# A change to a kernel

A Trainium2 kernel in Tile for eight cores. Each change is traced through the code before it is run; then its result is given, and at the end why.

## The inputs

From the reference program:

~~~python
kernel_name = 'mk_conv_attn_hybrid_d2_conv_nchw768_r2_1fb899'
~~~

The reference program's inputs, by name, type and shape, before any split over the cores:

~~~text
x: bfloat16 [8, 384, 32, 32]
L0_conv_conv_w: bfloat16 [384, 412]
L0_conv_conv_b: bfloat16 [384]
L1_attn_Wq: bfloat16 [384, 384]
L1_attn_Wk: bfloat16 [384, 384]
L1_attn_Wv: bfloat16 [384, 384]
L1_attn_Wo: bfloat16 [384, 384]
L1_attn_bo: bfloat16 [384]
L1_ffn_in_weight: bfloat16 [1536, 384]
L1_ffn_in_bias: bfloat16 [1536]
L1_ffn_out_weight: bfloat16 [1536, 384]
~~~

## The kernel

This version passes the check below.

~~~python
from contextlib import ExitStack
from concourse import mybir
import concourse.bass as bass
from concourse.libnrt import (
    PhysicalAddress,
    get_dma_mask_from_physical,
    logical_to_physical_core_id,
)
BF = mybir.dt.bfloat16
F32 = mybir.dt.float32
ALU = mybir.AluOpType
AF = mybir.ActivationFunctionType
AX = mybir.AxisListType
ET = mybir.EngineType
N = 1024
C = 384
NH = 12
HID = 1536
SCALE = 32 ** (-0.5)
QW = 256
LIMIT = 60.0
SENDS = [(0, 512), (512, 256), (768, 256)]
PIECES = [(ci, j) for ci in range(3) for j in range(3)]
def input_shard_spec():
    return {"x": (("core_a", "core_b", "hbm"), None, None, None)}
def _ap(view, offset, dims):
    return bass.AP(view.tensor, view.offset + offset, [list(view.ap[0])] + dims)
def kernel(tc, ins, outs):
    nc = tc.nc
    out = outs[0]
    pid = nc.sync.partition_id()
    x = ins["x"].rearrange("o (j p) h w -> (o p) j (h w)", p=128)
    V, S, G, PE, SP = nc.vector, nc.scalar, nc.gpsimd, nc.tensor, nc.sync
    with (
        tc.sbuf_pool(name="const", bufs=1) as cp,
        tc.sbuf_pool(name="acts", bufs=1) as ap_,
        tc.sbuf_pool(name="work", bufs=2) as wp,
        tc.sbuf_pool(name="pT", bufs=8) as pp,
        tc.psum_pool(name="ring", bufs=3) as rp,
        tc.psum_pool(name="acc", bufs=1) as accp,
        ExitStack() as es,
    ):
        def ring(dt=F32, name="ring"):
            return rp.tile([128, 2, 512 if dt == F32 else 1024], dt, name=name, tag="ring")
        tail = [False]
        strips = [False]
        def mm(o, lhsT, rhs, start, stop):
            if not strips[0]:
                PE.matmul(o, lhsT=lhsT, rhs=rhs, start=start, stop=stop)
                return
            for h in range(4):
                PE.matmul(o[32 * h:32 * h + 32], lhsT=lhsT[:, 32 * h:32 * h + 32], rhs=rhs, start=start, stop=stop,
                          tile_position=(0, 32 * h))
        def bank(tag, dt=F32):
            if tail[0] and tag == "fb":
                return ring(dt, "tb")[:, 0, :]
            return accp.tile([128, 512 if dt == F32 else 1024], dt, name=tag, tag=tag)
        pro = ExitStack()
        scr = pro.enter_context(tc.sbuf_pool(name="scr", bufs=1))
        S.preload_act_table_set("natural_log_exp_and_others")
        xs = scr.tile([128, 3, N], BF, name="xs")
        SP.dma_start(out=xs[:, 0], in_=x[:, 0])
        S.dma_start(out=xs[:, 1], in_=x[:, 1])
        SP.dma_start(out=xs[:, 2], in_=x[:, 2])
        wc_nat = scr.tile([128, 3, C + 28], BF, name="wc_nat")
        SP.dma_start(out=wc_nat[:], in_=ins["L0_conv_conv_w"].rearrange("(m p) c -> p m c", p=128))
        w_nat = {}
        for nm in ("Wq", "Wk", "Wv"):
            w_nat[nm] = scr.tile([128, 3, C], BF, name=f"{nm}_nat")
            SP.dma_start(out=w_nat[nm][:], in_=ins[f"L1_attn_{nm}"].rearrange("(m p) c -> p m c", p=128))
        bias_nat = cp.tile([18, 128], BF, name="bias_nat")
        SP.dma_start(out=bias_nat[0:3], in_=ins["L0_conv_conv_b"].rearrange("(m p) -> m p", p=128))
        SP.dma_start(out=bias_nat[3:6], in_=ins["L1_attn_bo"].rearrange("(m p) -> m p", p=128))
        SP.dma_start(out=bias_nat[6:18], in_=ins["L1_ffn_in_bias"].rearrange("(m p) -> m p", p=128))
        idf = cp.tile([128, 128], F32, name="idf")
        G.memset(idf[:], 0.0)
        G.affine_select(out=idf[:], in_=idf[:], pattern=[[-1, 128]], compare_op=ALU.not_equal,
                        fill=1.0, base=0, channel_multiplier=1)
        ident = cp.tile([128, 128], BF, name="ident")
        G.tensor_copy(out=ident[:], in_=idf[:])
        gind = scr.tile([128, 3, 32], F32, name="gind")
        G.memset(gind[:], 1.0 / 12)
        for j in range(3):
            G.affine_select(out=gind[:, j], in_=gind[:, j], pattern=[[-12, 32]], compare_op=ALU.is_ge,
                            fill=0.0, base=128 * j, channel_multiplier=1)
            G.affine_select(out=gind[:, j], in_=gind[:, j], pattern=[[12, 32]], compare_op=ALU.is_ge,
                            fill=0.0, base=11 - 128 * j, channel_multiplier=-1)
        gindT = scr.tile([32, C], F32, name="gindT")
        G.memset(gindT[:], 1.0)
        G.affine_select(out=gindT[:], in_=gindT[:], pattern=[[1, C]], compare_op=ALU.is_ge,
                        fill=0.0, base=0, channel_multiplier=-12)
        G.affine_select(out=gindT[:], in_=gindT[:], pattern=[[-1, C]], compare_op=ALU.is_ge,
                        fill=0.0, base=11, channel_multiplier=12)
        onef = cp.tile([128, 128], F32, name="onef")
        G.memset(onef[:], 1.0)
        regs = {}
        mean_w = cp.tile([128, 128], BF, name="mean_w")
        G.memset(mean_w[:], 1.0 / C)
        ones_w = cp.tile([128, 128], BF, name="ones_w")
        G.memset(ones_w[:], 1.0)
        mask = cp.tile([128, 32], BF, name="mask")
        maskf = cp.tile([128, 32], F32, name="maskf")
        G.memset(maskf[:], 0.0)
        for q in range(4):
            G.affine_select(out=maskf[:], in_=maskf[:], pattern=[[-1, 32]], compare_op=ALU.not_equal,
                            fill=1.0, base=-32 * q, channel_multiplier=1)
        G.tensor_copy(out=mask[:], in_=maskf[:])
        hself = cp.tile([128, 4], F32, name="hself")
        G.memset(hself[:], 1.0)
        G.affine_select(out=hself[:], in_=hself[:], pattern=[[-32, 4]], compare_op=ALU.is_ge, fill=0.0, base=0, channel_multiplier=1)
        G.affine_select(out=hself[:], in_=hself[:], pattern=[[32, 4]], compare_op=ALU.is_ge, fill=0.0, base=31, channel_multiplier=-1)
        hsel = cp.tile([128, 4], BF, name="hsel")
        G.tensor_copy(out=hsel[:], in_=hself[:])
        fpad = scr.tile([128, 3, 38, 38], BF, name="fpad")
        G.memset(fpad[:, :, 0:3, :], 0.0)
        G.memset(fpad[:, :, 35:38, :], 0.0)
        G.memset(fpad[:, :, 3:35, 0:3], 0.0)
        G.memset(fpad[:, :, 3:35, 35:38], 0.0)
        invf = scr.tile([13, 104 + N + 104], BF, name="invf")
        G.memset(invf[:, 104 + N:], 0.0)
        corrP = scr.tile([13, 104 + N], BF, name="corrP")
        G.memset(corrP[:, 0:104], 0.0)
        def transpose_w_pe(src):
            pt = ring(BF, "ptw")
            for m in range(3):
                for j in range(3):
                    col = (j % 2) * C + m * 128
                    PE.transpose(pt[:, j // 2, col:col + 128], src[:, m, j * 128:(j + 1) * 128], ident[:])
            return pt
        def ptw_a(dst, pt, cpy):
            cpy(out=dst[:, 0:2, :], in_=pt[:, 0, 0:2 * C].rearrange("p (j c) -> p j c", j=2))
        def ptw_b(dst, pt, cpy):
            cpy(out=dst[:, 2, :], in_=pt[:, 1, 0:C])
        def row_sums(w, m, rs):
            junk = wp.tile([128, C], BF, name="junk", tag="junk")
            S.activation(out=junk[:], in_=w[:, m, :], func=AF.Copy, scale=-1.0 / C, accum_out=rs[:, m:m + 1])
        ms = es.enter_context(tc.manual_schedule(engines={ET.PE, ET.Activation, ET.DVE}))
        st = wp.tile([128, 3, 2, 6], F32, name="st")
        mv = wp.tile([128, 3, 2], F32, name="mv")
        for j in (0, 2):
            for hh in range(2):
                V.bn_stats(out=st[:, j, hh, :], in_=xs[:, j, hh * 512:(hh + 1) * 512])
            V.bn_aggr(out=mv[:, j, :], in_=st[:, j].rearrange("p a b -> p (a b)"))
        f2 = scr.tile([128, 3, N], BF, name="f2")
        S.activation(out=f2[:, 0], in_=xs[:, 1], func=AF.Square, scale=1.0 / 32, accum_out=mv[:, 1, 1:2])
        S.activation(out=f2[:, 1], in_=xs[:, 1], func=AF.Copy, scale=1.0 / 1024, accum_out=mv[:, 1, 0:1])
        sq = wp.tile([128, 2], F32, name="sq")
        m02 = mv[:, 0:3:2, :]
        V.tensor_mul(out=sq[:], in0=m02[:, :, 0], in1=m02[:, :, 0])
        V.tensor_add(out=m02[:, :, 1], in0=m02[:, :, 1], in1=sq[:])
        wcT = scr.tile([128, 3, C], BF, name="wcT")
        ptw = transpose_w_pe(wc_nat)
        pg = bank("fb")
        for j in (1, 0, 2):
            PE.matmul(pg[0:32, 0:2], lhsT=gind[:, j, :], rhs=mv[:, j, :], start=(j == 1), stop=(j == 2))
        rsum = {}
        for nm in ("Wq", "Wk", "Wv"):
            rsum[nm] = cp.tile([128, 3], F32, name=f"rs{nm}")
        def center_w(nm):
            for m in range(3):
                G.tensor_scalar(out=w_nat[nm][:, m, :], in0=w_nat[nm][:, m, :], scalar1=rsum[nm][:, m:m + 1], scalar2=1.0,
                                op0=ALU.add, op1=ALU.mult)
        gs = wp.tile([32, 4], F32, name="gs")
        V.tensor_copy(out=gs[:, 0:2], in_=pg[0:32, 0:2])
        V.tensor_mul(out=gs[:, 2:3], in0=gs[:, 0:1], in1=gs[:, 0:1])
        V.scalar_tensor_tensor(out=gs[:, 2:3], in0=gs[:, 1:2], scalar=1e-5, in1=gs[:, 2:3], op0=ALU.add, op1=ALU.subtract)
        ptw_b(wcT, ptw, V.tensor_copy)
        for m in range(2):
            row_sums(w_nat["Wq"], m, rsum["Wq"])
        S.activation(out=gs[:, 3:4], in_=gs[:, 2:3], func=AF.Ln)
        ab = wp.tile([32, 2], F32, name="ab")
        S.activation(out=ab[:, 0:1], in_=gs[:, 3:4], func=AF.Exp, scale=-0.5)
        V.scalar_tensor_tensor(out=ab[:, 1:2], in0=gs[:, 0:1], scalar=-1.0, in1=ab[:, 0:1], op0=ALU.mult, op1=ALU.mult)
        row_sums(w_nat["Wq"], 2, rsum["Wq"])
        for m in range(3):
            row_sums(w_nat["Wk"], m, rsum["Wk"])
        ptw_a(wcT, ptw, V.tensor_copy)
        center_w("Wq")
        wT = {nm: cp.tile([128, 3, C], BF, name=f"{nm}T") for nm in ("Wq", "Wk", "Wv")}
        center_w("Wk")
        pg2 = bank("pvden")
        for j in range(3):
            PE.matmul(pg2[:, 2 * j:2 * j + 2], lhsT=gindT[:, j * 128:(j + 1) * 128], rhs=ab[:], start=True, stop=True)
        abc = wp.tile([128, 3, 2], F32, name="abc")
        V.tensor_copy(out=abc[:], in_=pg2[:, 0:6].rearrange("p (j t) -> p j t", t=2))
        biasT = cp.tile([128, 18], F32, name="biasT")
        pb = bank("fb", BF)
        PE.transpose(pb[:, 0:18], bias_nat[:], ident[0:18, 0:18])
        S.copy(out=biasT[:], in_=pb[:, 0:18])
        fin = fpad[:, :, 3:35, 3:35]
        for j in range(3):
            V.tensor_scalar(out=fin[:, j], in0=xs[:, j].rearrange("p (r c) -> p r c", c=32), scalar1=abc[:, j, 0:1],
                            scalar2=abc[:, j, 1:2], op0=ALU.mult, op1=ALU.add)
        wcP = scr.tile([128, 3, 128], BF, name="wcP")
        G.memset(wcP[:], 0.0)
        wpv, wnv = wcP[:], wc_nat[:]
        for jj, kk in enumerate((2, 1, 0, 4, 5, 6, 3)):
            G.tensor_copy(out=_ap(wpv, jj, [[128, 3], [32, 4]]), in_=_ap(wnv, C + kk, [[C + 28, 3], [7, 4]]))
        sh = scr.tile([13, 4, 4, 32], BF, name="sh")
        G.memset(sh[:], 0.0)
        shv, idv = sh[:], ident[0:13, :]
        G.tensor_copy(out=_ap(shv, 0, [[129, 3], [32, 3]]), in_=_ap(idv, 0, [[1, 3], [3, 3]]))
        G.tensor_copy(out=_ap(shv, 96, [[129, 3]]), in_=_ap(idv, 10, [[1, 3]]))
        G.tensor_copy(out=_ap(shv, 387, [[32, 3], [1, 3]]), in_=_ap(idv, 0, [[3, 3], [1, 3]]))
        G.tensor_copy(out=_ap(shv, 483, [[1, 3]]), in_=_ap(idv, 10, [[1, 3]]))
        G.tensor_copy(out=_ap(shv, 390, [[32, 4]]), in_=_ap(idv, 9, [[0, 4]]))
        S.activation(out=f2[:, 0], in_=xs[:, 0], func=AF.Square, scale=abc[:, 0, 0:1], bias=abc[:, 0, 1:2])
        ptq = transpose_w_pe(w_nat["Wq"])
        ptw_a(wT["Wq"], ptq, S.copy)
        ptw_b(wT["Wq"], ptq, S.copy)
        for j in (1, 2):
            V.tensor_mul(out=f2[:, j].rearrange("p (r c) -> p r c", c=32), in0=fin[:, j], in1=fin[:, j])
        gsb = scr.tile([128, 8, 152], BF, name="gsb")
        dg = scr.tile([128, 8, 13, 32], BF, name="dg")
        t16 = scr.tile([128, 8, 13, 16], BF, name="t16")
        t8 = scr.tile([128, 8, 13, 8], BF, name="t8")
        t4 = scr.tile([128, 8, 13, 4], BF, name="t4")
        tp = scr.tile([128, 8, 13, 2], BF, name="tp")
        mk = mask[:]
        STEPS = (33, 32, 31, 1)
        def gram(bb):
            pgm = ring(F32, "pgm")
            b0 = 2 * bb
            for b2 in range(2):
                for j in range(3):
                    for q in range(4):
                        r = 4 * (b0 + b2) + q
                        PE.matmul(pgm[32 * q:32 * q + 32, b2, 0:152], lhsT=fpad[:, j, 3 + r, 3:35],
                                  rhs=fpad[:, j, r + 3:r + 7, :].rearrange("p a b -> p (a b)"),
                                  start=(j == 0), stop=(j == 2), tile_position=(0, 32 * q))
            S.copy(out=gsb[:, b0:b0 + 2, :], in_=pgm[:, :, 0:152])
        def pick(b0, nb):
            gv = gsb[:, b0:b0 + nb]
            for r0, n, off, step in ((0, 3, 42, 39), (3, 3, 41, 38), (6, 3, 40, 37), (9, 4, 3, 1)):
                V.tensor_mul(out=dg[:, b0:b0 + nb, r0:r0 + n, :], in0=_ap(gv, off, [[152, nb], [step, n], [1, 32]]),
                             in1=_ap(mk, 0, [[0, nb], [0, n], [1, 32]]))
        def tree(b0, nb):
            src = dg
            for w, dst in ((16, t16), (8, t8), (4, t4), (2, tp)):
                V.tensor_add(out=dst[:, b0:b0 + nb], in0=src[:, b0:b0 + nb, :, 0:w], in1=src[:, b0:b0 + nb, :, w:2 * w])
                src = dst
        lnt = scr.tile([13, N], F32, name="lnt")
        invs = scr.tile([13, N], BF, name="invs")
        gram(0)
        pb2 = bank("fb", BF)
        for m in range(3):
            PE.transpose(pb2[:, m * 128:(m + 1) * 128], wcP[:, m, :], ident[:])
        gram(1)
        wccT = scr.tile([128, C], BF, name="wccT")
        S.copy(out=wccT[:], in_=pb2[:, 0:C])
        pick(0, 2)
        pn = ring(F32, "pn")
        for hh in range(2):
            hs = slice(hh * 512, (hh + 1) * 512)
            for j in range(3):
                PE.matmul(pn[0:13, hh, :], lhsT=ones_w[:, 0:13], rhs=f2[:, j, hh * 512:(hh + 1) * 512], start=(j == 0), stop=(j == 2))
            V.tensor_scalar_max(out=lnt[:, hs], in0=pn[0:13, hh, :], scalar1=1e-24)
            if hh == 0:
                for m in range(2):
                    row_sums(w_nat["Wv"], m, rsum["Wv"])
                gram(2)
                pick(2, 2)
            S.activation(out=lnt[:, hs], in_=lnt[:, hs], func=AF.Ln)
            S.activation(out=invf[:, 104 + hh * 512:104 + (hh + 1) * 512], in_=lnt[:, hs], func=AF.Exp, scale=-0.5)
            if hh == 0:
                gram(3)
        tree(0, 4)
        pick(4, 4)
        tree(4, 4)
        iv = invf[0:1, :]
        for fam, (r0, n, k0, E) in enumerate(((0, 3, 1, SP), (3, 3, 1, SP), (6, 3, 1, S), (9, 4, 0, G))):
            step = STEPS[fam]
            E.dma_start(out=invs[r0:r0 + n, :],
                        in_=bass.AP(iv.tensor, iv.offset + 104 + k0 * step, [list(iv.ap[0]), [step, n], [1, N]]))
        row_sums(w_nat["Wv"], 2, rsum["Wv"])
        center_w("Wv")
        ptk = transpose_w_pe(w_nat["Wk"])
        ptw_a(wT["Wk"], ptk, S.copy)
        ptw_b(wT["Wk"], ptk, S.copy)
        wo_nat = cp.tile([128, 3, C], BF, name="Wo_nat")
        SP.dma_start(out=wo_nat[:], in_=ins["L1_attn_Wo"].rearrange("(m p) c -> p m c", p=128))
        win_nat = cp.tile([128, 12, C], BF, name="win_nat")
        SP.dma_start(out=win_nat[:], in_=ins["L1_ffn_in_weight"].rearrange("(m p) c -> p m c", p=128))
        wout = cp.tile([128, 12, C], BF, name="wout")
        SP.dma_start(out=wout[:], in_=ins["L1_ffn_out_weight"].rearrange("(m p) c -> p m c", p=128))
        t = ap_.tile([128, 3, N], BF, name="t")
        pcA, pcB, pcC = ring(F32, "pcA"), ring(F32, "pcB"), ring(F32, "pcC")
        pcv = {(0, 0): pcA[:, 0, :], (1, 0): pcA[:, 1, :], (0, 1): pcB[:, 0, :], (1, 1): pcB[:, 1, :],
               (2, 0): pcC[:, 0, :], (2, 1): pcC[:, 1, :]}
        def conv_f(m, hh):
            for j in range(3):
                PE.matmul(pcv[m, hh], lhsT=wcT[:, j, m * 128:(m + 1) * 128],
                          rhs=fpad[:, j, 3 + 16 * hh:19 + 16 * hh, 3:35], start=(j == 0), stop=False)
            if m == 2:
                PE.matmul(pcv[m, hh], lhsT=ident[:], rhs=xs[:, m, hh * 512:(hh + 1) * 512], start=False, stop=False)
        corrA = scr.tile([128, N], BF, name="corrA")
        tsq = scr.tile([128, 3, N], BF, name="tsq")
        def corr_raw(hh):
            pc = bank(("pvden", "fb")[hh])
            for b in range(4 * hh, 4 * hh + 4):
                for q in range(2):
                    PE.matmul(pc[0:13, (b % 4) * 128:(b % 4 + 1) * 128], lhsT=tp[:, b, :, q], rhs=ident[:],
                              start=(q == 0), stop=(q == 1))
            hs = slice(hh * 512, (hh + 1) * 512)
            V.tensor_mul(out=corrP[:, 104 + hh * 512:104 + (hh + 1) * 512], in0=pc[0:13, :], in1=invs[:, hs])
        def corr_shift(hh):
            pc = bank(("pvden", "fb")[hh])
            for k in range(4):
                for f in range(4):
                    o = 104 + hh * 512 - (STEPS[f] * (k + 1) if k < 3 else 0)
                    PE.matmul(pc[32 * f:32 * f + 32, :], lhsT=sh[:, k, f, :], rhs=corrP[:, o:o + 512],
                              start=(k == 0), stop=(k == 3), tile_position=(0, 32 * f))
            S.copy(out=corrA[:, hh * 512:(hh + 1) * 512], in_=pc[:])
        def conv_mm(hh):
            hs = slice(hh * 512, (hh + 1) * 512)
            for m in (2, 0, 1):
                PE.matmul(pcv[m, hh], lhsT=wccT[:, m * 128:(m + 1) * 128], rhs=corrA[:, hs], start=False, stop=True)
        def conv_t(hh):
            hs = slice(hh * 512, (hh + 1) * 512)
            S.activation(out=t[:, 2, hs], in_=pcv[2, hh], func=AF.Identity, bias=biasT[:, 2:3])
            for m in (0, 1):
                V.scalar_tensor_tensor(out=t[:, m, hs], in0=pcv[m, hh], scalar=biasT[:, m:m + 1],
                                       in1=xs[:, m, hs], op0=ALU.add, op1=ALU.add)
        def conv_sq(hh):
            hs = slice(hh * 512, (hh + 1) * 512)
            S.activation(out=tsq[:, 2, hs], in_=t[:, 2, hs], func=AF.Square)
            S.activation(out=tsq[:, 0, hs], in_=t[:, 0, hs], func=AF.Square)
            V.tensor_mul(out=tsq[:, 1, hs], in0=t[:, 1, hs], in1=t[:, 1, hs])
        for hh in range(2):
            hs = slice(hh * 512, (hh + 1) * 512)
            V.tensor_mul(out=invs[:, hs], in0=invs[:, hs], in1=invf[:, 104 + hh * 512:104 + (hh + 1) * 512])
        rsum["Win"] = cp.tile([128, 12], F32, name="rsWin")
        for m in range(6):
            row_sums(win_nat, m, rsum["Win"])
        conv_f(0, 0)
        conv_f(1, 0)
        corr_raw(0)
        conv_f(0, 1)
        conv_f(1, 1)
        corr_raw(1)
        conv_f(2, 0)
        corr_shift(0)
        conv_f(2, 1)
        conv_mm(0)
        conv_t(0)
        conv_sq(0)
        corr_shift(1)
        def ln_stats(pm, p2, src, srcsq):
            for j in range(3):
                mm(pm, lhsT=mean_w[:], rhs=src(j), start=(j == 0), stop=(j == 2))
            for j in range(3):
                mm(p2, lhsT=mean_w[:], rhs=srcsq(j), start=(j == 0), stop=(j == 2))
        def ln_var(pm, p2, w, mu_sq):
            mu = wp.tile([128, w], F32, name="ln_mu", tag=f"ln_mu{w}")
            mu_sq(mu[:], pm)
            V.scalar_tensor_tensor(out=mu[:], in0=p2, scalar=1e-5, in1=mu[:], op0=ALU.add, op1=ALU.subtract)
            V.tensor_scalar_max(out=mu[:], in0=mu[:], scalar1=1e-5)
            return mu
        def ln_rstd(dst, mu):
            S.activation(out=mu[:], in_=mu[:], func=AF.Ln)
            S.activation(out=dst, in_=mu[:], func=AF.Exp, scale=-0.5)
        def sq_act(o, i):
            S.activation(out=o, in_=i, func=AF.Square)
        def sq_dve(o, i):
            V.tensor_copy(out=o, in_=i)
            G.tensor_mul(out=o, in0=o, in1=o)
        rstd = ap_.tile([128, N], BF, name="rstd")
        qT = ap_.tile([128, 3, N], BF, name="qT")
        kT = ap_.tile([128, 3, N], BF, name="kT")
        vv = ap_.tile([128, 8, C], BF, name="vv")
        rT = wp.tile([128, 8], F32, name="rT")
        def proj_qk(dst, nm, m, hh, ps):
            hs = slice(hh * 512, (hh + 1) * 512)
            for j in range(3):
                mm(ps, lhsT=wT[nm][:, j, m * 128:(m + 1) * 128], rhs=t[:, j, hs], start=(j == 0), stop=(j == 2))
            V.tensor_mul(out=dst[:, m, hs], in0=ps, in1=rstd[:, hs])
        def mm_v(b, ps):
            for j in range(3):
                mm(ps, lhsT=t[:, j, b * 128:(b + 1) * 128], rhs=wT["Wv"][:, j, :], start=(j == 0), stop=(j == 2))
        def ev_v(b, ps, E):
            if E is S:
                S.activation(out=vv[:, b, :], in_=ps, func=AF.Copy, scale=rT[:, b:b + 1])
            else:
                V.tensor_scalar(out=vv[:, b, :], in0=ps, scalar1=rT[:, b:b + 1], scalar2=None, op0=ALU.mult)
        def rstd_cols(hh, pr):
            for b in range(4 * hh, 4 * hh + 4):
                PE.matmul(pr[:, b:b + 1], lhsT=rstd[0:1, b * 128:(b + 1) * 128], rhs=ones_w[0:1, 0:1], start=True, stop=True)
            V.tensor_copy(out=rT[:, 4 * hh:4 * hh + 4], in_=pr[:, 4 * hh:4 * hh + 4])
        h0, h1 = slice(0, 512), slice(512, 1024)
        quarters = (slice(0, QW), slice(QW, 2 * QW))
        pva = bank("pvden", BF)
        for m in range(3):
            for j in range(2):
                PE.transpose(pva[:, j * C + m * 128:j * C + (m + 1) * 128], w_nat["Wv"][:, m, j * 128:(j + 1) * 128], ident[:])
        pms = ring(F32, "pms")
        ln_stats(pms[:, 0, :], pms[:, 1, :], lambda j: t[:, j, h0], lambda j: tsq[:, j, h0])
        pvb = bank("fb", BF)
        for m in range(3):
            PE.transpose(pvb[:, m * 128:(m + 1) * 128], w_nat["Wv"][:, m, 256:384], ident[:])
        V.tensor_copy(out=wT["Wv"][:, 0:2, :], in_=pva[:, 0:2 * C].rearrange("p (j c) -> p j c", j=2))
        V.tensor_copy(out=wT["Wv"][:, 2, :], in_=pvb[:, 0:C])
        for m in range(6, 8):
            row_sums(win_nat, m, rsum["Win"])
        conv_mm(1)
        mus = []
        for q in quarters:
            mu = wp.tile([128, QW], F32, name="ln_mu", tag="ln_mu")
            sq_act(mu[:], pms[:, 0, q])
            mus.append(mu)
        def var_q(i):
            mu, p2 = mus[i], pms[:, 1, quarters[i]]
            V.scalar_tensor_tensor(out=mu[:], in0=p2, scalar=1e-5, in1=mu[:], op0=ALU.add, op1=ALU.subtract)
            V.tensor_scalar_max(out=mu[:], in0=mu[:], scalar1=1e-5)
        var_q(0)
        conv_t(1)
        pk, pq = bank("pvden"), bank("fb")
        for nm, o in (("Wk", pk[:]), ("Wq", pq[:])):
            for j in range(3):
                PE.matmul(o, lhsT=wT[nm][:, j, 0:128], rhs=t[:, j, h0], start=(j == 0), stop=(j == 2))
        S.activation(out=tsq[:, 2, h1], in_=t[:, 2, h1], func=AF.Square)
        ln_rstd(rstd[:, quarters[0]], mus[0])
        var_q(1)
        pm1 = ring(F32, "pm1")
        for j in range(3):
            PE.matmul(pm1[:, 0, :], lhsT=mean_w[:], rhs=t[:, j, h1], start=(j == 0), stop=(j == 2))
        V.tensor_mul(out=kT[:, 0, quarters[0]], in0=pk[:, quarters[0]], in1=rstd[:, quarters[0]])
        V.tensor_mul(out=qT[:, 0, quarters[0]], in0=pq[:, quarters[0]], in1=rstd[:, quarters[0]])
        S.activation(out=tsq[:, 0, h1], in_=t[:, 0, h1], func=AF.Square)
        V.tensor_mul(out=tsq[:, 1, h1], in0=t[:, 1, h1], in1=t[:, 1, h1])
        ln_rstd(rstd[:, quarters[1]], mus[1])
        V.tensor_mul(out=kT[:, 0, quarters[1]], in0=pk[:, quarters[1]], in1=rstd[:, quarters[1]])
        V.tensor_mul(out=qT[:, 0, quarters[1]], in0=pq[:, quarters[1]], in1=rstd[:, quarters[1]])
        o_sb = ap_.tile([128, 3, N], BF, name="o_sb")
        t2 = ap_.tile([128, 3, N], BF, name="t2")
        n2 = ap_.tile([128, 3, N], BF, name="n2")
        winT = cp.tile([128, 3, HID], BF, name="winT")
        WoT = cp.tile([128, 3, C], BF, name="WoT")
        def scores(c, g, kp):
            units = []
            for hp in range(2):
                units.append(ring(F32, "s"))
            for k2 in range(2):
                kb = 2 * kp + k2
                for h in range(4):
                    PE.matmul(units[h // 2][:, h % 2, k2 * QW:(k2 + 1) * QW],
                              lhsT=kT[32 * h:32 * h + 32, g, kb * 128:(kb + 1) * 128],
                              rhs=qT[32 * h:32 * h + 32, g, c * QW:(c + 1) * QW], start=True, stop=True,
                              tile_position=(32 * h, 0))
            return units
        mid = []
        def exps(units):
            pts = []
            for u in units:
                pt = pp.tile([128, 2, 2, QW], BF, name="pt", tag="pt")
                S.activation(out=pt[:].rearrange("p h k q -> p h (k q)"), in_=u[:], func=AF.Exp, scale=SCALE)
                pts.append(pt)
                if mid and len(pts) == 1:
                    mid.pop(0)()
            return pts
        def pvden(acc, g, kp, pts):
            for k2 in range(2):
                kb = 2 * kp + k2
                for h in range(4):
                    PE.matmul(acc[32 * h:32 * h + 32, 0:QW], lhsT=vv[:, kb, (4 * g + h) * 32:(4 * g + h + 1) * 32],
                              rhs=pts[h // 2][:, h % 2, k2, :], start=(kb == 0), stop=False, tile_position=(0, 32 * h))
                for h in range(4):
                    PE.matmul(acc[32 * h:32 * h + 32, QW:2 * QW], lhsT=ones_w[:, 0:32],
                              rhs=pts[h // 2][:, h % 2, k2, :], start=False, stop=(kb == 7), tile_position=(0, 32 * h))
        def normalise(acc, c, g, last):
            if last:
                rec = wp.tile([128, QW], F32, name="rec", tag="rec")
                S.activation(out=rec[:], in_=acc[:, QW:2 * QW], func=AF.Ln)
                S.activation(out=rec[:], in_=rec[:], func=AF.Exp, scale=-1.0)
                V.tensor_mul(out=o_sb[:, g, c * QW:(c + 1) * QW], in0=acc[:, 0:QW], in1=rec[:])
                return
            pd = wp.tile([128, 2 * QW], F32, name="pd", tag="pd")
            V.tensor_copy(out=pd[:], in_=acc[:])
            def part(k):
                d = pd[:, QW + k * 128:QW + (k + 1) * 128]
                V.reciprocal(out=d, in_=d)
                E = V if g == 2 else G
                E.tensor_mul(out=o_sb[:, g, c * QW + k * 128:c * QW + (k + 1) * 128], in0=pd[:, k * 128:(k + 1) * 128], in1=d)
            def whole():
                d = pd[:, QW:2 * QW]
                S.activation(out=d, in_=d, func=AF.Ln)
                S.activation(out=d, in_=d, func=AF.Exp, scale=-1.0)
                V.tensor_mul(out=o_sb[:, g, c * QW:(c + 1) * QW], in0=pd[:, 0:QW], in1=d)
            later.extend([whole] if c == 3 or (c == 2 and g == 2) else [lambda: part(0), lambda: part(1)])
        def fill_proj():
            def square(nm, g, hh, E):
                w_, src = (0, qT) if nm == "Wq" else (1, kT)
                hs = slice(hh * 512, (hh + 1) * 512)
                E.tensor_mul(out=hid[0][:, 6 * w_ + 2 * g + hh, :], in0=src[:, g, hs], in1=src[:, g, hs])
            for nm, hh in (("Wk", 0), ("Wk", 1), ("Wq", 0)):
                square(nm, 0, hh, G)
            pr = bank("fb")
            rstd_cols(1, pr)
            items = [3, 4, 5, 6, 7, (kT, "Wk", 1, 0), (qT, "Wq", 1, 0), (kT, "Wk", 1, 1), (kT, "Wk", 2, 0), (qT, "Wq", 2, 0),
                     (kT, "Wk", 2, 1), (qT, "Wq", 0, 1), (qT, "Wq", 1, 1), (qT, "Wq", 2, 1)]
            for it in items:
                ps = bank("fb")
                if isinstance(it, int):
                    mm_v(it, ps[:, 0:C])
                    ev_v(it, ps[:, 0:C], V)
                else:
                    proj_qk(*it, ps)
                    square(*it[1:], G)
                yield
        def fill_flag():
            while "proj" not in done:
                yield "blocked"
            nq = wp.tile([128, 2, 12], F32, name="nq")
            for w_ in range(2):
                pn2 = bank("fb")
                for b in range(8):
                    for g in range(3):
                        PE.matmul(pn2[:, b * 12 + 4 * g:b * 12 + 4 * g + 4], lhsT=hid[0][:, 6 * w_ + 2 * g + b // 4, (b % 4) * 128:(b % 4 + 1) * 128],
                                  rhs=hsel[:], start=True, stop=True)
                V.tensor_reduce(out=nq[:, w_, :], in_=pn2[:, 0:96].rearrange("p (b h) -> p h b", h=12), op=ALU.max, axis=AX.X)
                yield
            yield from pause(1)
            pn3 = bank("fb")
            for w_ in range(2):
                PE.transpose(pn3[0:12, w_ * 128:(w_ + 1) * 128], nq[:, w_, :], idf[:])
            nm2 = wp.tile([12, 2], F32, name="nm2")
            V.tensor_reduce(out=nm2[:], in_=pn3[0:12, 0:256].rearrange("p (w t) -> p w t", w=2), op=ALU.max, axis=AX.X)
            bad = wp.tile([12, 1], F32, name="bad")
            V.tensor_mul(out=bad[:], in0=nm2[:, 0:1], in1=nm2[:, 1:2])
            V.tensor_scalar(out=bad[:], in0=bad[:], scalar1=(LIMIT / SCALE) ** 2, scalar2=None, op0=ALU.is_le)
            V.tensor_scalar(out=bad[:], in0=bad[:], scalar1=-1.0, scalar2=1.0, op0=ALU.mult, op1=ALU.add)
            yield from pause(1)
            pf = bank("fb")
            PE.matmul(pf[:, 0:1], lhsT=onef[0:12, :], rhs=bad[:], start=True, stop=True)
            V.tensor_copy(out=mine[:], in_=pf[:, 0:1].to_broadcast([128, 2]))
            yield
            cc.remote_dma_broadcast_einops(every[:], mine[:], remote_sem=cc.sems[len(PIECES)], repeat="R p f -> S p R f")
            cc.wait_inc(cc.sems[len(PIECES)], 16, acquire=[every[:]])
        def exact_chunk(c):
            for g in range(3):
                acc = bank("pvden")
                neg = wp.tile([128, QW], BF, name="neg", tag="neg")
                for h in range(4):
                    r = slice(32 * h, 32 * h + 32)
                    r1 = slice(32 * h, 32 * h + 1)
                    mx = wp.tile([128, 2, 2], F32, name="mx", tag="mx")
                    for qt in range(2):
                        for hh in range(2):
                            sc = bank("fb")
                            q0 = c * QW + qt * 128
                            PE.matmul(sc[:], lhsT=qT[r, g, q0:q0 + 128], rhs=kT[r, g, hh * 512:(hh + 1) * 512],
                                      start=True, stop=True, tile_position=(32 * h, 0))
                            V.tensor_reduce(out=mx[:, qt, hh:hh + 1], in_=sc[:], op=ALU.max, axis=AX.X)
                    mb = wp.tile([128, 2], BF, name="mb", tag="mb")
                    V.tensor_reduce(out=mb[:], in_=mx[:], op=ALU.max, axis=AX.X)
                    pt_ = bank("fb", BF)
                    for qt in range(2):
                        PE.transpose(pt_[0:1, qt * 128:(qt + 1) * 128], mb[:, qt:qt + 1], ident[:])
                    V.tensor_scalar(out=neg[r1, :], in0=pt_[0:1, 0:QW], scalar1=-1.0, scalar2=None, op0=ALU.mult)
                    for kb in range(8):
                        sc = bank("fb")
                        PE.matmul(sc[:, 0:QW], lhsT=kT[r, g, kb * 128:(kb + 1) * 128], rhs=qT[r, g, c * QW:(c + 1) * QW],
                                  start=True, stop=False, tile_position=(32 * h, 0))
                        PE.matmul(sc[:, 0:QW], lhsT=ones_w[r1, :], rhs=neg[r1, :], start=False, stop=True, tile_position=(32 * h, 0))
                        pe_ = wp.tile([128, QW], BF, name="pe_", tag="pe_")
                        S.activation(out=pe_[:], in_=sc[:, 0:QW], func=AF.Exp, scale=SCALE)
                        PE.matmul(acc[r, 0:QW], lhsT=vv[:, kb, (4 * g + h) * 32:(4 * g + h + 1) * 32], rhs=pe_[:],
                                  start=(kb == 0), stop=False, tile_position=(0, 32 * h))
                        PE.matmul(acc[r, QW:2 * QW], lhsT=ones_w[:, 0:32], rhs=pe_[:],
                                  start=False, stop=(kb == 7), tile_position=(0, 32 * h))
                rec = wp.tile([128, QW], F32, name="rec", tag="rec")
                V.reciprocal(out=rec[:], in_=acc[:, QW:2 * QW])
                V.tensor_mul(out=o_sb[:, g, c * QW:(c + 1) * QW], in0=acc[:, 0:QW], in1=rec[:])
        def fill_transpose(dst, src, rows):
            blocks = [(j, m) for j in range(3) for m in range(rows)]
            flat = dst[:].rearrange("p j o -> p (j o)")
            for b0 in range(0, len(blocks), 8):
                pt = bank("fb", BF)
                n = len(blocks[b0:b0 + 8])
                for i, (j, m) in enumerate(blocks[b0:b0 + 8]):
                    PE.transpose(pt[:, i * 128:(i + 1) * 128], src[:, m, j * 128:(j + 1) * 128], ident[:])
                V.tensor_copy(out=flat[:, b0 * 128:(b0 + n) * 128], in_=pt[:, 0:n * 128])
                yield
        def fill_weights():
            yield from fill_transpose(WoT, wo_nat, 3)
        def fill_win():
            yield from fill_transpose(winT, win_nat, 12)
        def where(c):
            for i, (s0, w) in enumerate(SENDS):
                if s0 <= c * QW < s0 + w:
                    return i, slice(c * QW - s0, (c + 1) * QW - s0)
        def fill_pre(c):
            qs = slice(c * QW, (c + 1) * QW)
            ci, cs = where(c)
            while "Wo" not in done:
                yield "blocked"
            for ms in ((0, 1), (2,)):
                po = bank("fb")
                for m in ms:
                    o = po[:, (m % 2) * QW:(m % 2 + 1) * QW]
                    for j in range(3):
                        mm(o, lhsT=WoT[:, j, m * 128:(m + 1) * 128], rhs=o_sb[:, j, qs], start=(j == 0), stop=(j == 2))
                for m in ms:
                    V.scalar_tensor_tensor(out=t2[:, m, qs], in0=po[:, (m % 2) * QW:(m % 2 + 1) * QW], scalar=biasT[:, 3 + m:4 + m],
                                           in1=t[:, m, qs], op0=ALU.add, op1=ALU.add)
                yield
            tq = wp.tile([128, 3, QW], BF, name="tq", tag="tq")
            V.tensor_mul(out=tq[:], in0=t2[:, :, qs], in1=t2[:, :, qs])
            yield from pause(1)
            pms = bank("fb")
            ln_stats(pms[:, 0:QW], pms[:, QW:2 * QW], lambda j: t2[:, j, qs], lambda j: tq[:, j, :])
            st2 = wp.tile([128, 2 * QW], F32, name="st2", tag="st2")
            V.tensor_copy(out=st2[:], in_=pms[:])
            mu = st2[:, 0:QW]
            V.tensor_mul(out=mu[:], in0=mu[:], in1=mu[:])
            V.scalar_tensor_tensor(out=mu[:], in0=st2[:, QW:2 * QW], scalar=1e-5, in1=mu[:], op0=ALU.add, op1=ALU.subtract)
            V.tensor_scalar_max(out=mu[:], in0=mu[:], scalar1=1e-5)
            yield
            if c == 2:
                while "pre1" not in done:
                    yield "blocked"
                for _ in range(2):
                    next(held[0])
                    yield
            else:
                yield from pause(2)
            r2 = wp.tile([128, QW], BF, name="r2", tag="r2")
            ln_rstd(r2[:], mu)
            V.tensor_mul(out=n2[:, :, qs], in0=t2[:, :, qs], in1=_ap(r2[:], 0, [[0, 3], [1, QW]]))
            mark[c] = 0
            if c == 2:
                next(held[0])
                yield
            else:
                yield from pause(1)
            while "win" not in done:
                yield "blocked"
            if c == 1:
                yield from fill_ffn1(c, 0, 3)
                held[:] = [fill_ffn1(c, 3, 6)]
            else:
                yield from fill_ffn1(c, 0, 6)
        def fill_ffn1(c, k0, k1):
            qs = slice(c * QW, (c + 1) * QW)
            ci, cs = where(c)
            h_ = hid[ci]
            for k2 in range(k0, k1):
                ph = spare[0][:, 0, :] if spare and k2 % 2 else bank("fb")
                for i in range(2):
                    k = 2 * k2 + i
                    for j in range(3):
                        mm(ph[:, i * QW:(i + 1) * QW], lhsT=winT[:, j, k * 128:(k + 1) * 128], rhs=n2[:, j, qs],
                           start=(j == 0), stop=(j == 2))
                bv = biasT[:, 6 + 2 * k2:8 + 2 * k2]
                V.tensor_add(out=h_[:, 2 * k2:2 * k2 + 2, cs], in0=ph[:].rearrange("p (k q) -> p k q", k=2), in1=_ap(bv, 0, [[1, 2], [0, QW]]))
                mark[c] += 1
                yield
        def gelu0():
            for k in range(0, 12, 3):
                S.activation(out=hid[0][:, k:k + 3, :], in_=hid[0][:, k:k + 3, :], func=AF.Gelu)
        def fill_out(ci):
            s0, w = SENDS[ci]
            h_ = hid[ci]
            while not ({"pre0", "pre1"} <= done and 2 in mark):
                yield "blocked"
            gelu0()
            burst[0] = 7
            spare.append(ring(F32, "spare"))
            yield
            while mark[2] < 6:
                yield "blocked"
            spare.clear()
            for k in (0, 4, 8):
                S.activation(out=hid[1][:, k:k + 4], in_=hid[1][:, k:k + 4], func=AF.Gelu)
            S.preload_act_table_set("natural_log_exp_and_others")
            for m in range(3):
                py = bank("fb")
                for k in range(12):
                    mm(py[:, 0:w], lhsT=wout[:, k, m * 128:(m + 1) * 128], rhs=h_[:, k, :], start=(k == 0), stop=(k == 11))
                    if k % 3 == 2 and k < 11 and m:
                        yield True
                V.tensor_add(out=yt[ci][:, m, :], in0=py[:, 0:w], in1=t2[:, m, s0:s0 + w])
                send(cc, ci, m)
                yield
        def phys(arm, r):
            return logical_to_physical_core_id(arm.logical - arm.logical % 8 + r, arm.node_id_4, trn_type="TRN2")
        def send(cc, ci, j):
            s0, w = SENDS[ci]
            sem = cc.sems[PIECES.index((ci, j))]
            js = slice(j, j + 1)
            for arm in tc.SwitchCoreId([ET.Pool], n=128):
                r = arm.logical % 8
                dst = phys(arm, 0)
                if r:
                    pa = PhysicalAddress.from_phys(dst)
                    cc.remote_dma(recv[ci][:, r - 1, js], yt[ci][:, js], remote_sem=sem, pid=pa.pnc,
                                  routing_id=pa.rid, dma_engine_mask=get_dma_mask_from_physical(phys(arm, r), dst))
                else:
                    tot = sum(bin(get_dma_mask_from_physical(phys(arm, q), dst)).count("1") for q in range(1, 8))
                    cc.wait_entry_barrier(synchronizes=[recv[0][:]])
                    cc.wait_inc(sem, tot, acquire=[recv[ci][:, :, js]])
            with tc.If(pid == 0):
                SP.dma_start(out=orr[:, 0, js, s0:s0 + w], in_=yt[ci][:, js])
                SP.dma_start(out=orr[:, 1:8, j, s0:s0 + w], in_=recv[ci][:, :, j])
        def pre_tail(c, fill):
            qs = slice(c * QW, (c + 1) * QW)
            ci, cs = where(c)
            po = ring(F32, "po")
            tq = wp.tile([128, 3, QW], BF, name="tq", tag="tq")
            oo = [po[:, m // 2, (m % 2) * QW:(m % 2 + 1) * QW] for m in range(3)]
            for j in range(3):
                if j == 2:
                    fill(1)
                for m in range(3):
                    PE.matmul(oo[m], lhsT=WoT[:, j, m * 128:(m + 1) * 128], rhs=o_sb[:, j, qs], start=(j == 0 and m != 1),
                              stop=(j == 2 and m > 0))
            for m in range(3):
                V.scalar_tensor_tensor(out=t2[:, m, qs], in0=oo[m], scalar=biasT[:, 3 + m:4 + m], in1=t[:, m, qs],
                                       op0=ALU.add, op1=ALU.add)
                S.activation(out=tq[:, m, :], in_=t2[:, m, qs], func=AF.Square)
            fill(1)
            pm = ring(F32, "pm")[:, 0, 0:QW]
            p2 = bank("pvden")[:, 0:QW]
            for j in range(3):
                PE.matmul(pm, lhsT=mean_w[:], rhs=t2[:, j, qs], start=(j == 0), stop=(j == 2))
            fill(1)
            for j in range(3):
                PE.matmul(p2, lhsT=mean_w[:], rhs=tq[:, j, :], start=(j == 0), stop=(j == 2))
            mu = ln_var(pm, p2, QW, sq_act)
            r2 = wp.tile([128, QW], BF, name="r2", tag="r2")
            ln_rstd(r2[:], mu)
            fill(4)
            for j in range(3):
                V.tensor_mul(out=n2[:, j, qs], in0=t2[:, j, qs], in1=r2[:])
            h_ = hid[ci]
            for k4 in range(3):
                ph = ring(F32, "ph")
                for i in range(4):
                    k = 4 * k4 + i
                    o = ph[:, i // 2, (i % 2) * QW:(i % 2 + 1) * QW]
                    for j in range(3):
                        PE.matmul(o, lhsT=winT[:, j, k * 128:(k + 1) * 128], rhs=n2[:, j, qs], start=(j == 0), stop=(j == 2))
                for i in range(4):
                    k = 4 * k4 + i
                    S.activation(out=h_[:, k, cs], in_=ph[:, i // 2, (i % 2) * QW:(i % 2 + 1) * QW], func=AF.Gelu, bias=biasT[:, 6 + k:7 + k])
        def out_tail(ci):
            s0, w = SENDS[ci]
            for m in range(3):
                py = ring(F32, "py")[:, 0, :]
                for k in range(12):
                    PE.matmul(py[:, 0:w], lhsT=wout[:, k, m * 128:(m + 1) * 128], rhs=hid[ci][:, k, :], start=(k == 0), stop=(k == 11))
                    if k in (3, 7):
                        yield
                V.tensor_add(out=yt[ci][:, m, :], in0=py[:, 0:w], in1=t2[:, m, s0:s0 + w])
                send(cc, ci, m)
                yield
        steps = [(c, g, kp) for g in range(3) for c in (0, 1) for kp in range(4)] + [(c, g, kp) for c in (2, 3) for g in range(3) for kp in range(4)]
        units = scores(*steps[0])
        for j in range(3):
            PE.matmul(pm1[:, 1, :], lhsT=mean_w[:], rhs=tsq[:, j, h1], start=(j == 0), stop=(j == 2))
        pr = bank("fb")
        rstd_cols(0, pr)
        mu1 = []
        mid.append(lambda: mu1.append(ln_var(pm1[:, 0, :], pm1[:, 1, :], 512, sq_act)))
        pts = exps(units)
        for b in range(2):
            pv2 = bank(("pvden", "fb")[b])
            mm_v(b, pv2[:, 0:C])
            ev_v(b, pv2[:, 0:C], V)
        units = scores(*steps[1])
        pk1 = bank("pvden")
        for j in range(3):
            PE.matmul(pk1[:], lhsT=wT["Wk"][:, j, 0:128], rhs=t[:, j, h1], start=(j == 0), stop=(j == 2))
        def second_half():
            ln_rstd(rstd[:, h1], mu1[0])
            V.tensor_mul(out=kT[:, 0, h1], in0=pk1[:], in1=rstd[:, h1])
        pv2 = bank("fb")
        mm_v(2, pv2[:, 0:C])
        ev_v(2, pv2[:, 0:C], V)
        mid.append(second_half)
        pro.close()
        late = es.enter_context(tc.sbuf_pool(name="late", bufs=1))
        recv = [late.tile([128, 7, 3, w], BF, name=f"recv{i}") for i, (_, w) in enumerate(SENDS)]
        yt = [late.tile([128, 3, w], BF, name=f"y{i}") for i, (_, w) in enumerate(SENDS)]
        orr = out.rearrange("b (j p) h w -> p b j (h w)", p=128)
        every = late.tile([128, 8, 2], F32, name="every")
        mine = late.tile([128, 2], F32, name="mine")
        yx = late.tile([128, 3, N], BF, name="yx")
        recv_x = nc.dram_tensor("recv_x", [7, 128, 3 * N], BF, kind="Internal")
        hid = [late.tile([128, 12, w], BF, name=f"hid{i}") for i, (_, w) in enumerate(SENDS)]
        def center_win(m):
            G.tensor_scalar(out=win_nat[:, m, :], in0=win_nat[:, m, :], scalar1=rsum["Win"][:, m:m + 1], scalar2=1.0, op0=ALU.add, op1=ALU.mult)
        cur = [0]
        burst = [0]
        spare = []
        held = []
        mark = {}
        def pause(n):
            t0 = cur[0]
            while cur[0] < t0 + n:
                yield "blocked"
        fillers = [(0, fill_proj(), "proj"), (0, fill_flag(), "flag"), (9, fill_weights(), "Wo"), (16, fill_win(), "win")]
        later = []
        holder = []
        done = set()
        with tc.collective(replica_groups=[list(range(8))], shared_outs=[r[:] for r in recv] + [every[:], recv_x.ap()], sems=len(PIECES) + 2) as cc:
            def run_filler(i, n):
                while n > 0:
                    progressed = False
                    for f in list(holder) or [f for f in fillers if f[0] <= i]:
                        r = next(f[1], "end")
                        if r == "blocked":
                            continue
                        progressed = True
                        if r == "end":
                            fillers.remove(f)
                            holder.clear()
                            done.add(f[2])
                        else:
                            n -= 1
                            holder[:] = [f] if r else []
                            if not r:
                                fillers.remove(f)
                                fillers.append(f)
                        break
                    if not progressed:
                        return
            prev = pts
            acc = None
            strips[0] = True
            for i in range(1, len(steps) + 1):
                c, g, kp = steps[i - 1]
                cur[0] = i
                if 2 <= i < 6:
                    row_sums(win_nat, i + 6, rsum["Win"])
                if 4 <= i < 16:
                    center_win(i - 4)
                if i < len(steps):
                    pts = exps(units)
                if i + 1 < len(steps):
                    units = scores(*steps[i + 1])
                n = 2 if i in (2, 4) or i >= 38 else (1.25 if 23 <= i else 1)
                k = int(n * (i + 1)) - int(n * i)
                if k == 2 and i < len(steps) - 2:
                    run_filler(i, 1)
                if kp == 0:
                    acc = bank("pvden")
                pvden(acc, g, kp, prev)
                if kp == 3:
                    normalise(acc, c, g, i == len(steps))
                    if g == 2 and c < 3:
                        fillers.append((i + (2 if c == 2 else 4), fill_pre(c), f"pre{c}"))
                        if c == 1:
                            fillers.append((i, fill_out(0), "out0"))
                prev = pts
                if i < len(steps) - 1:
                    run_filler(i, 1)
                if burst[0]:
                    k, burst[0] = burst[0], 0
                    run_filler(i, k)
                if kp != 3 and later:
                    later.pop(0)()
            while later:
                later.pop(0)()
            tail[0] = True
            strips[0] = False
            o1 = out_tail(1)
            def fill(n):
                for _ in range(n):
                    if fillers:
                        run_filler(1000, 1)
                    else:
                        next(o1, None)
            pre_tail(3, fill)
            while fillers:
                run_filler(1000, 1)
            for _ in o1:
                pass
            for _ in out_tail(2):
                pass
            gi = ap_.tile([1, 2], mybir.dt.int32, name="gi")
            gf = wp.tile([1, 2], F32, name="gf")
            V.tensor_reduce(out=gf[:], in_=every[0:1].rearrange("p r f -> p f r"), op=ALU.add, axis=AX.X)
            V.tensor_copy(out=gi[:], in_=gf[:])
            over = nc.values_load(gi[0:1, 0:1], min_val=0, max_val=96)
            with tc.If(over > 0):
                tail[0] = False
                for c in range(4):
                    exact_chunk(c)
                for c in range(4):
                    for _ in fill_pre(c):
                        cur[0] += 1
                for ci, (s0, w) in enumerate(SENDS):
                    S.activation(out=hid[ci][:], in_=hid[ci][:], func=AF.Gelu)
                    for m in range(3):
                        py = bank("pvden")
                        for k in range(12):
                            PE.matmul(py[:, 0:w], lhsT=wout[:, k, m * 128:(m + 1) * 128], rhs=hid[ci][:, k, :], start=(k == 0), stop=(k == 11))
                        V.tensor_add(out=yx[:, m, s0:s0 + w], in0=py[:, 0:w], in1=t2[:, m, s0:s0 + w])
                for arm in tc.SwitchCoreId([ET.Pool], n=128):
                    r = arm.logical % 8
                    dst = phys(arm, 0)
                    if r:
                        pa = PhysicalAddress.from_phys(dst)
                        cc.remote_dma(recv_x.ap()[r - 1], yx[:].rearrange("p j n -> p (j n)"), remote_sem=cc.sems[len(PIECES) + 1], pid=pa.pnc,
                                      routing_id=pa.rid, dma_engine_mask=get_dma_mask_from_physical(phys(arm, r), dst))
                    else:
                        tot = sum(bin(get_dma_mask_from_physical(phys(arm, q), dst)).count("1") for q in range(1, 8))
                        cc.wait_inc(cc.sems[len(PIECES) + 1], tot, acquire=[recv_x.ap()])
                with tc.If(pid == 0):
                    SP.dma_start(out=orr[:, 0], in_=yx[:])
                    for r in range(7):
                        SP.dma_start(out=orr[:, r + 1], in_=recv_x.ap()[r].rearrange("p (j n) -> p j n", j=3))
~~~

## The check

Each version is built for the chip and then run in the instruction-level simulator with its race detector on. The run must end, and the outputs must be finite and agree with the reference within bounds. A version can fail by a data race, a semaphore race, a deadlock, NaN or inf, wrong values, a read of memory that it has not written, or a refusal by the build. The simulator fills memory that was never written with NaN and refuses most reads of bytes that still belong to an earlier tile. Tile gives a tile its slot at its first write; tiles of one tag take their slots in the order in which the code first writes them, while other ready work may be reordered; a deadlock over slots is found when the kernel is built.

## Change 1, to the kernel above

~~~diff
--- before.py
+++ after.py
@@ -493,11 +493,12 @@
                 E.tensor_mul(out=hid[0][:, 6 * w_ + 2 * g + hh, :], in0=src[:, g, hs], in1=src[:, g, hs])
             for nm, hh in (("Wk", 0), ("Wk", 1), ("Wq", 0)):
                 square(nm, 0, hh, G)
-            pr = bank("fb")
-            rstd_cols(1, pr)
-            items = [3, 4, 5, 6, 7, (kT, "Wk", 1, 0), (qT, "Wq", 1, 0), (kT, "Wk", 1, 1), (kT, "Wk", 2, 0), (qT, "Wq", 2, 0),
+            items = [(kT, "Wk", 1, 0), 3, 4, 5, 6, 7, (qT, "Wq", 1, 0), (kT, "Wk", 1, 1), (kT, "Wk", 2, 0), (qT, "Wq", 2, 0),
                      (kT, "Wk", 2, 1), (qT, "Wq", 0, 1), (qT, "Wq", 1, 1), (qT, "Wq", 2, 1)]
-            for it in items:
+            for n_, it in enumerate(items):
+                if n_ == 1:
+                    pr = bank("fb")
+                    rstd_cols(1, pr)
                 ps = bank("fb")
                 if isinstance(it, int):
                     mm_v(it, ps[:, 0:C])
@@ -824,6 +825,7 @@
                         break
                     if not progressed:
                         return
+            run_filler(0, 1)
             prev = pts
             acc = None
             strips[0] = True
~~~

### Trace

1. The diff, hunk by hunk.
- Hunk 1a: `pr = bank("fb")` and `rstd_cols(1, pr)` leave the head of `fill_proj`. Tag `fb` (one PSUM slot), `rT[:, 4:8]` and `rstd[0:1, 512:1024]` are involved.
- Hunk 1b: `(kT, "Wk", 1, 0)` moves to the front of `items`, touching `kT[:, 1, 0:512]`, `rstd[:, 0:512]` and `hid[0]` plane 8.
- Hunk 1c: the `rstd_cols` pair is now issued when `n_ == 1`, before item 3.
- Hunk 2: `run_filler(0, 1)` is called once before the step loop, inside the collective, ahead of `strips[0] = True`.

2. What the new call runs. With i = 0 the filter `f[0] <= i` admits `fill_proj` and `fill_flag`. `fill_proj` is first in the list, so `next` runs its head, then item 0 up to the first `yield`. n falls to 0 and the generator goes to the list's end. `fill_flag` is not entered.

3. Is item 0 ready? `proj_qk(kT, "Wk", 1, 0, ps)` reads `wT["Wk"]`, `t[:, j, hs]` with hs = 0:512, and `rstd[:, 0:512]`. Both quarters of that rstd half were written by `ln_rstd(rstd[:, quarters[0]], mus[0])` and its partner. `strips[0]` is still False, so `mm` issues one full-width matmul, with SBUF operands and a PSUM output of 512 fp32, one bank. Its square reads `kT[:, 1, 0:512]`, just written. This item closes.

4. Bank `fb`: the previous holder is `pv2` for `mm_v(2, ...)`, whose reader `ev_v(2, ...)` is already issued on the Vector engine. The new holder's reader follows its matmuls directly. `pk1` is in `pvden`, whose pending reader `second_half` does not share the slot. No slot cycle appears here.

5. Does `rstd_cols(1, pr)` come after its rstd? It reads `rstd[0:1, b * 128:...]` for b = 4..7, columns 512..1023. That half is written by `ln_rstd(rstd[:, h1], mu1[0])` in `second_half`, queued by `mid.append(second_half)` and popped in `exps` at i = 1. The second `next` on `fill_proj` comes at the end of trip i = 1, after `exps`, so this moved read follows its writer. It also precedes `ev_v(3, ...)`, which needs `rT` only at column 3, and the later ones at 4..7.

6. V blocks in time? At i = 1, `pvden` with kp = 0 reads vv 0 and 1; the trip ends with item 3. At i = 2, kp = 1 reads 2 and 3, after item 4 was issued (k = 2). At i = 3 blocks 4 and 5 are read, item 5 having closed trip 2. At i = 4 blocks 6 and 7 are read: 6 came at the end of trip 3 and 7 from the extra call. The extra leading item exactly offsets the extra call, so this closes.

7. The rest of the head of `fill_proj` is still executed at the new call: `for nm, hh in (("Wk", 0), ("Wk", 1), ("Wq", 0)): square(nm, 0, hh, G)`. Trip ("Wk", 0) reads `kT[:, 0, 0:512]`, written in two quarters. Trip ("Wq", 0) reads `qT[:, 0, 0:512]`, likewise written. Trip ("Wk", 1) reads `kT[:, 0, 512:1024]`. Who writes those bytes?

8. The only writer of plane 0, half 1 of kT is `V.tensor_mul(out=kT[:, 0, h1], in0=pk1[:], in1=rstd[:, h1])` inside `second_half`. The single earlier `exps` popped the `ln_var` lambda; `second_half` was appended afterwards. It is popped by `exps` in trip i = 1, after `run_filler(0, 1)`. `items` holds no `(kT, "Wk", 0, 1)`. So the square is traced before the write, and dependencies follow trace order: the later write waits for this read, not the reverse. Before the change the head ran at the end of trip 1, behind the pop.

9. What is in those bytes? `kT` is allocated once in `acts` with bufs=1, outside `scr`, so no earlier tile owns them; they are never-written memory, filled with NaN. GpSimd reads 512 bf16 columns on 128 partitions into `hid[0][:, 1, :]`. Those would go on through `pn2` into the flag. No schedule rescues it, since the edge points the wrong way.

10. Weighing: the moved `rstd_cols`, item order, bank `fb` and V timing hold. The certain fault is the GpSimd square of `kT[:, 0, 512:1024]` before its only writer. It is met as a read of unwritten memory, ahead of any NaN reaching the flag or an output; a report naming the NaN instead is the next possibility.

Verdict before the run: it reads memory that it has not written, or goes out of bounds (chance of passing: 3 in 100).

### Result

The version read memory that it had not written, or went out of bounds.

~~~text
concourse.bass_interp.WorkerFailure: Worker process crashed during simulation: 1 (exit code 1), 2 (exit code 1), 3 (exit code 1), 4 (exit code 1), 5 (exit code 1), 6 (exit code 1), 7 (exit code 1), 8 (exit code 1)
Worker 1 raised RuntimeError: Attempt to read data for sbuf tensor kT_589 (id: 76) accessed memory that's uninitialized
(The other workers' errors are in this exception's `raised`, and on stderr.)
~~~

## Trying a fix

Steps 7 and 8 of the trace found this fault: the uninitialized tensor `kT_589` that worker 1 names is `kT`, read by the ("Wk", 1) square of `fill_proj`. A repair has to issue that square behind `second_half`; the `n_ == 1` branch, where `rstd_cols(1, pr)` already waits for the same function, is such a place.

~~~diff
--- before.py
+++ after.py
@@ -492,5 +492,5 @@
                 hs = slice(hh * 512, (hh + 1) * 512)
                 E.tensor_mul(out=hid[0][:, 6 * w_ + 2 * g + hh, :], in0=src[:, g, hs], in1=src[:, g, hs])
-            for nm, hh in (("Wk", 0), ("Wk", 1), ("Wq", 0)):
+            for nm, hh in (("Wk", 0), ("Wq", 0)):
                 square(nm, 0, hh, G)
             items = [(kT, "Wk", 1, 0), 3, 4, 5, 6, 7, (qT, "Wq", 1, 0), (kT, "Wk", 1, 1), (kT, "Wk", 2, 0), (qT, "Wq", 2, 0),
@@ -500,4 +500,5 @@
                     pr = bank("fb")
                     rstd_cols(1, pr)
+                    square("Wk", 0, 1, G)
                 ps = bank("fb")
                 if isinstance(it, int):
~~~

The `n_ == 1` branch first runs at the end of trip 1, after `exps` has popped `second_half`, so the square follows its writer and still precedes `fill_flag`, which waits for "proj". No tile is added. The remaining risk is the filler schedule: `fill_proj` and the flag end earlier, which could shift `fill_out` and its spare ring tile. The pauses and the fixed starts of `fill_pre` appear to absorb that. Chance of passing: 89 in 100.

The patched version passed the check.

The run confirms that the version with the ("Wk", 1) square under `n_ == 1` passes the check; it was not run on a chip. The patch cures the fault: the square is now issued behind its writer. It keeps the early call, the moved item and the moved `rstd_cols`, and gives up only this one square's place at the head. The whole loop of three squares could have moved to the same branch instead.

## Why change 1 failed

The deciding rule is that a value must be written in traced order before it is read, since dependencies follow that order. It comes from the code and the message. In the kernel before change 1 the same loop stood at the head of `fill_proj` and was protected because the generator was first entered at the end of trip 1.

On a chip (not run) the square would take stale bytes. They feed the maximum behind `bad`, so the guard for `exact_chunk` would not see the real keys 512 to 1023 of group 0: it could be missed or taken needlessly.

The trace in hindsight. The forecast was right. Steps 7 and 8 decided it, and both hold.

Step 9 is false in one index: "into `hid[0][:, 1, :]`". For `"Wk"`, `w_` is 1, so `6 * w_ + 2 * g + hh` is 6 + 0 + 1 = 7.

Recounted and holding: plane 8 for the moved item (6 + 2 + 0), one item in trip 1, two each in trips 2 and 4, one in trip 3, so blocks 3 to 7 are issued before `pvden` reads them.

The message settles that the unwritten read is met before any NaN is reported. The patched version passes with the early call, the moved item and the moved `rstd_cols` kept, which agrees with steps 3 to 6.

To carry over. When a generator is first resumed earlier, check everything up to its first `yield`, not only the item meant to move, against writers still queued in deferred callbacks such as those in `mid`.
